# Routing phase re-pipelined: z-row stores issued from the scalar queue, vector operands prepared two tiles ahead, and each group's one-hot and table work split in halves across turns

A Trainium2 kernel in raw Bass, reviewed for correctness before it was run.

## The reference

~~~python
import numpy as np
import jax
import jax.numpy as jnp
def _softmax(x, axis=-1):
    return jax.nn.softmax(x, axis=axis)
def _gelu(x):
    return jax.nn.gelu(x, approximate=True)
def _silu(x):
    return jax.nn.silu(x)
def _sigmoid(x):
    return jax.nn.sigmoid(x)
def _layernorm(x, axis=-1, eps=1e-05):
    m = jnp.mean(x, axis=axis, keepdims=True)
    v = jnp.var(x, axis=axis, keepdims=True)
    return (x - m) / jnp.sqrt(v + eps)
def _scatter_add(tgt, idx, src, axis=0):
    return tgt.at[idx].add(src)
def _segment_sum(src, seg, n):
    return jax.ops.segment_sum(src, seg, n)
kernel_name = 'mk_adaln_ffn_d1_seqx_r4_9cc64b'
def setup_inputs(seed: int=0):
    np.random.seed(seed)
    _w = jnp.asarray
    def _rec_inputs():
        import jax
        import jax.numpy as jnp
        _rk = jax.random.key(seed)
        x = -0.000125 + 0.9999 * jax.random.normal(jax.random.fold_in(_rk, 1), (64, 64, 512), jnp.float32)
        _lenS = 64 - jax.random.randint(jax.random.fold_in(_rk, 7), (64,), 0, max(1, 64 // 4) + 1, jnp.int32)
        _lenS2 = 64 - jax.random.randint(jax.random.fold_in(_rk, 8), (64,), 0, max(1, 64 // 4) + 1, jnp.int32)
        itok_B_0_7 = jax.random.randint(jax.random.fold_in(_rk, 11), (64,), 0, 8, jnp.int32)
        fside_8xS_0 = -0.00162727 + 0.0609077 * jax.random.normal(jax.random.fold_in(_rk, 12), (8, 64), jnp.float32)
        return (x, itok_B_0_7, fside_8xS_0)
    x, itok_B_0_7, fside_8xS_0 = _rec_inputs()
    def _L0_cond_setup():
        import jax, jax.numpy as jnp
        import numpy as np
        B, C, T = (64, 64, 512)
        D, N = (64, 8)
        key = jax.random.key(seed)
        k_x, k_s, k_w, k_b = jax.random.split(key, 4)
        scale = 1.0 / np.sqrt(C)
        x = jax.random.normal(k_x, (B, C, T), dtype=jnp.float32)
        subjects = jax.random.randint(k_s, (B,), 0, N, dtype=jnp.int64)
        weights = jax.random.normal(k_w, (N, C, D), dtype=jnp.float32) * scale
        bias = jax.random.normal(k_b, (N, D), dtype=jnp.float32) * scale
        return {'x': x, 'subjects': subjects, 'weights': weights, 'bias': bias}
    _L0_cond_all = _L0_cond_setup()
    _L0_cond_in = {k: v for k, v in _L0_cond_all.items() if k in ('weights',)}
    del _L0_cond_all
    def _L0_ffn_setup():
        import jax, jax.numpy as jnp
        import numpy as np
        TOP_K = 2
        EPS = 1e-06
        key = jax.random.key(seed)
        ks = jax.random.split(key, 5)
        B, S, D, E = (4, 512, 512, 8)
        sd = 1.0 / np.sqrt(D)
        return {'x': jax.random.normal(ks[0], (B, S, D), jnp.float32), 'router_w': jax.random.normal(ks[1], (D, E), jnp.float32) * sd, 'router_b': jnp.zeros((E,), jnp.float32), 'expert_w': jax.random.normal(ks[2], (E, D, D), jnp.float32) * sd, 'expert_b': jnp.zeros((E, D), jnp.float32), 'proj_w': jax.random.normal(ks[3], (D, D), jnp.float32) * sd, 'proj_b': jnp.zeros((D,), jnp.float32), 'norm_w': jnp.ones((D,), jnp.float32)}
    _L0_ffn_all = _L0_ffn_setup()
    _L0_ffn_in = {k: v for k, v in _L0_ffn_all.items() if k in ('router_w', 'router_b', 'expert_w', 'expert_b', 'proj_w', 'proj_b', 'norm_w')}
    del _L0_ffn_all
    return {'x': x, 'itok_B_0_7': itok_B_0_7, 'fside_8xS_0': fside_8xS_0, 'L0_cond_weights': _L0_cond_in['weights'], 'L0_ffn_router_w': _L0_ffn_in['router_w'], 'L0_ffn_router_b': _L0_ffn_in['router_b'], 'L0_ffn_expert_w': _L0_ffn_in['expert_w'], 'L0_ffn_expert_b': _L0_ffn_in['expert_b'], 'L0_ffn_proj_w': _L0_ffn_in['proj_w'], 'L0_ffn_proj_b': _L0_ffn_in['proj_b'], 'L0_ffn_norm_w': _L0_ffn_in['norm_w']}
def reference(x, itok_B_0_7, fside_8xS_0, L0_cond_weights, L0_ffn_router_w, L0_ffn_router_b, L0_ffn_expert_w, L0_ffn_expert_b, L0_ffn_proj_w, L0_ffn_proj_b, L0_ffn_norm_w):
    import jax
    import jax.numpy as jnp
    def _L0_cond_ref(x, subjects, weights, bias):
        import jax, jax.numpy as jnp
        import numpy as np
        B, C, T = (64, 64, 512)
        D, N = (64, 8)
        w = weights[subjects]
        b = bias[subjects]
        out = jnp.einsum('bct,bcd->bdt', x, w)
        out = out + b[:, :, None]
        return out
    def _L0_ffn_ref(x, router_w, router_b, expert_w, expert_b, proj_w, proj_b, norm_w):
        import jax, jax.numpy as jnp
        import numpy as np
        TOP_K = 2
        EPS = 1e-06
        B, S, D = x.shape
        E = router_b.shape[0]
        logits = jnp.einsum('bsd,de->bse', x, router_w) + router_b
        topk_vals, topk_idx = jax.lax.top_k(logits, TOP_K)
        topk_w = jax.nn.softmax(topk_vals, axis=-1)
        full_w = jnp.sum(jax.nn.one_hot(topk_idx, E, dtype=x.dtype) * topk_w[..., None], axis=-2)
        xf = x.reshape(-1, D)
        h = jnp.einsum('td,edf->etf', xf, expert_w) + expert_b[:, None, :]
        expert_out = jax.nn.silu(h)
        combined = jnp.einsum('etf,te->tf', expert_out, full_w.reshape(-1, E)).reshape(B, S, D)
        out = jnp.einsum('bsd,df->bsf', combined, proj_w) + proj_b
        y = x + out
        rms = jnp.sqrt(jnp.mean(y * y, axis=-1, keepdims=True) + EPS)
        return norm_w * (y / rms)
    x = x + _L0_ffn_ref(_L0_cond_ref(x, itok_B_0_7, L0_cond_weights, fside_8xS_0), L0_ffn_router_w, L0_ffn_router_b, L0_ffn_expert_w, L0_ffn_expert_b, L0_ffn_proj_w, L0_ffn_proj_b, L0_ffn_norm_w)
    return x
_drawn_inputs = setup_inputs
def setup_inputs(seed=0):
    import zlib
    import numpy as np
    out = dict(_drawn_inputs(seed))
    spreads = {'L0_ffn_router_b': (0.0, 0.1),
     'L0_ffn_expert_b': (0.0, 0.1),
     'L0_ffn_proj_b': (0.0, 0.1),
     'L0_ffn_norm_w': (1.0, 0.2)}
    factors = {}
    for name, (base, spread) in spreads.items():
        noise = np.random.default_rng([zlib.crc32(name.encode()), seed]).standard_normal(out[name].shape)
        drawn = base * np.exp(spread * noise) if base else spread * noise
        out[name] = jnp.asarray(drawn.astype(out[name].dtype))
    for name, factor in factors.items():
        out[name] = (out[name] * factor).astype(out[name].dtype)
    return out
~~~

## The kernel before

This version passed the check below.

Parts that the change does not touch are left out, as marked.

~~~python
from contextlib import ExitStack
import concourse.bass as bass
from concourse import mybir
F32 = mybir.dt.float32
F32R = mybir.dt.float32r
F16 = mybir.dt.float16
BF16 = mybir.dt.bfloat16
I32 = mybir.dt.int32
U32 = mybir.dt.uint32
ALU = mybir.AluOpType
ACT = mybir.ActivationFunctionType
AX = mybir.AxisListType
P = 128
TOP_K = 2
RING = 4
LOG_P = 7
EPS = 1e-6
def run_tiles(eng, n, body, lead=1):
    for t in range(lead * RING):
        body(t, t % RING, t // RING)
    turns = (n - 1) // RING
    with eng.Fori(lead, turns) as turn:
        for s in range(RING):
            body(turn * RING + s, s, turn)
    for t in range(turns * RING, n):
        body(t, t % RING, turns)
def held_values(nc, eng, table, first, n, most):
    return nc.values_load_multi_w_load_instructions(table[0:1, bass.ds(first, n)], engines=[eng.engine],
                                                    min_val=0, max_val=most)[1]
def from_tile(t, k):
    return not isinstance(t, int) or t >= k
def adaln_moe_ffn(nc, x, subject, side, cond_w, router_w, router_b, expert_w, expert_b, proj_w, proj_b, norm_w, out):
    B, C, T = x.shape
    E, _, D = cond_w.shape
    assert B * D % P == 0 and 2 * C == P and 2 * D == P and side.shape == (E, D)
    NT = B * D // P
    KC = T // P
    assert KC == RING and E == NT // RING == 8 and T == 512
    AHEAD = RING - 1
    SLOT_TILES = TOP_K * NT + E - 1
    LOCAL = NT
    NC = E * LOCAL
    assert SLOT_TILES % RING == RING - 1
    SHIFT_LOCAL = LOCAL.bit_length() - 1
    W_EXPERT = KC * T
    SHIFT_W, SHIFT_B = W_EXPERT.bit_length() - 1, T.bit_length() - 1
    MID = NT * P // 2
# ... lines 48 to 50 left out
    z_dram = nc.dram_tensor("z_rows", [NT * P, T], F32).ap()
    y_dram = nc.dram_tensor("expert_rows", [SLOT_TILES * P, T], F32).ap()
    base = (nc.sbuf_base + 63) // 64 * 64
    top = [base]
    def sb(name, shape, dt, at=None):
        size = 1
        for n in shape[1:]:
# ... lines 58 to 74 left out
    X_RAW, Z_ROW, Z_T, W_RAW, Z_SLOT, Y_SLOT = 0, 4, 8, 10, 0, 4
# ... lines 76 to 158 left out
    with ExitStack() as ctx:
        bank = [ctx.enter_context(nc.psum_tensor(f"bank{i}", [P, T], F32)) for i in range(8)]
# ... lines 161 to 164 left out
        def sem(name):
            return ctx.enter_context(nc.semaphore(name))
        x_loaded = [sem(f"x_loaded{s}") for s in range(RING)]
        w_loaded = [sem(f"w_loaded{s}") for s in range(RING)]
        z_stored = [sem(f"z_stored{s}") for s in range(RING)]
        zg_loaded = [sem(f"zg_loaded{s}") for s in range(RING)]
        y_stored = [sem(f"y_stored{s}") for s in range(RING)]
# ... lines 172 to 178 left out
        cw_hi_done, cw_ready, bias_ready = (sem(n) for n in ("cw_hi_done", "cw_ready", "bias_ready"))
        bd_ready, x_hi_done, x_split = sem("bd_ready"), sem("x_hi_done"), sem("x_split")
        z_mm, z_ready, zt_mm, zt_ready, logit_mm = (sem(n) for n in ("z_mm", "z_ready", "zt_mm", "zt_ready", "logit_mm"))
        w_hi_done, w_lo_done = sem("w_hi_done"), sem("w_lo_done")
        logit_copied, chosen_ready, rank_mm, rank_read = (
            sem(n) for n in ("logit_copied", "chosen_ready", "rank_mm", "rank_read"))
        onehot_ready, table_mm = sem("onehot_ready"), sem("table_mm")
        dve_step = sem("dve_step")
        onehot_step, tail_step = sem("onehot_step"), sem("tail_step")
        sum_ready, count_mm, table_read, tiles_known, rows_known = (
            sem(n) for n in ("sum_ready", "count_mm", "table_read", "tiles_known", "rows_known"))
        gate_exp, gates_ready = sem("gate_exp"), sem("gates_ready")
        p_hi_done, p_lo_done = sem("p_hi_done"), sem("p_lo_done")
        idx_ready, g_tr, g_hi_done, g_split, h_mm, h_read, y_ready = (
            sem(n) for n in ("idx_ready", "g_tr", "g_hi_done", "g_split", "h_mm", "h_read", "y_ready"))
        idx2_ready, ca_done, c_done, c_tr, c_hi_done, c_split, o_mm, pb_step, yv_done, ssq_done, rms_done, rinv_done, n_done, o_done = (
            sem(n) for n in ("idx2_ready", "ca_done", "c_done", "c_tr", "c_hi_done", "c_split", "o_mm", "pb_step",
                             "yv_done", "ssq_done", "rms_done", "rinv_done", "n_done", "o_done"))
        passed_pool, passed_dve = sem("passed_pool"), sem("passed_dve")
        block = ctx.enter_context(nc.Block())
        @block.sync
        def _(sp):
            for half in range(2):
                sp.dma_start(cw_raw[half * C:(half + 1) * C, :, :], cond_w.rearrange("e c d -> c e d")).then_inc(cw_loaded, 16)
            sp.dma_start(subj[:, :], subject.partition_broadcast(P)).then_inc(subj_loaded, 16)
            with nc.allow_non_contiguous_dma("8 x 64 side table, turned on its way in"):
                for half in range(2):
                    sp.dma_start(side_t[half * D:(half + 1) * D, :], side.rearrange("e d -> d e")).then_inc(small_loaded, 16)
            sp.dma_start(rw[:, :, :], router_w.rearrange("(c k) e -> k c e", k=P)).then_inc(small_loaded, 16)
            sp.dma_start(rb[:, :], router_b.partition_broadcast(P)).then_inc(small_loaded, 16)
            def store_z(t, s, turn):
                sp.wait_ge(z_ready, t + 1)
                sp.dma_start(z_dram[bass.ds(t * P, P), :], rows[:, Z_ROW + s, :]).then_inc(z_stored[s], 16)
            def routing(t, s, turn):
                if from_tile(t, RING):
                    sp.wait_ge(x_split, t - RING + 1)
                sp.dma_start(rows[:, X_RAW + s, :], x_rows[bass.ds(t * P, P), :]).then_inc(x_loaded[s], 16)
                if from_tile(t, RING):
                    sp.wait_ge(w_lo_done, t - RING + 1)
                sp.dma_start(rows[:, W_RAW + s, :], w_rows[bass.ds(t * P, P), :]).then_inc(w_loaded[s], 16)
                if from_tile(t, 3):
                    store_z(t - 3, (s + 1) % RING, None)
            run_tiles(sp, NT, routing)
            for t in range(NT - 3, NT):
                store_z(t, t % RING, None)
            for s in range(RING):
                sp.wait_ge(w_lo_done, NT - RING + s + 1)
                sp.dma_start(rows[:, W_RAW + s, :], proj_w[s * P:(s + 1) * P, :]).then_inc(w_loaded[s], 16)
            sp.wait_ge(z_mm, NT)
            sp.dma_start(eb_all[:, :], expert_b.rearrange("e f -> (e f)").partition_broadcast(P)).then_inc(eb_loaded, 16)
            def store_y(t, s, turn):
                sp.wait_ge(y_ready, t + 1)
                sp.dma_start(y_dram[bass.ds(t * P, P), :], rows[:, Y_SLOT + s, :]).then_inc(y_stored[s], 16)
            run_tiles(sp, SLOT_TILES, store_y)
            sp.wait_ge(h_mm, SLOT_TILES)
            sp.dma_start(pb_two[:, :], proj_b.partition_broadcast(2)).then_inc(pn_loaded, 16)
            sp.dma_start(nw_all[:, :], norm_w.partition_broadcast(P)).then_inc(pn_loaded, 16)
            def store_o(t, s):
                sp.wait_ge(o_done, t + 1)
                sp.dma_start(out_rows[bass.ds(t * P, P), :], o_row[:, s, :]).then_inc(o_stored[s], 16)
            def output(t, s, turn):
                if from_tile(t, RING):
                    sp.wait_ge(o_done, t - RING + 1)
                sp.dma_start(z_res[:, s, :], z_dram[bass.ds(t * P, P), :]).then_inc(xz_loaded[s], 16)
                sp.dma_start(x_res[:, s, :], x_rows[bass.ds(t * P, P), :]).then_inc(xz_loaded[s], 16)
                if from_tile(t, RING):
                    store_o(t - RING, s)
            run_tiles(sp, NT, output)
            for t in range(NT - RING, NT):
                store_o(t, t % RING)
            for s in range(RING):
                sp.wait_ge(o_stored[s], 16 * (NT // RING))
        @block.gpsimd
        def _(pool):
# ... lines 253 to 281 left out
            for s in range(RING):
                pool.wait_ge(z_stored[s], 16 * (NT // RING))
            pool.wait_ge(x_split, NT)
            pool.wait_ge(tiles_known, 1)
            pool.wait_ge(table_read, 1)
            combos = []
            def gather(t, s, turn):
                if s == 0:
                    combos[:] = held_values(nc, pool, combo_i, t, min(RING, SLOT_TILES - t) if isinstance(t, int) else RING, NC - 1)
                if from_tile(t, RING):
                    pool.wait_ge(zg_loaded[s], 16 * turn)
                    pool.wait_ge(g_tr, t - RING + 1)
                    waited()
                g.tensor_copy(idx_ring[:, s:s + 1], token_of[:, bass.ds(combos[s], 1)]).then_inc(idx_ready, 1)
                pool.wait_ge(idx_ready, t + 1)
                waited()
                g.indirect_dma_start(rows[:, Z_SLOT + s, :], None, z_dram[:, :],
                                     bass.IndirectOffsetOnAxis(idx_ring[:, s:s + 1], 0)).then_inc(zg_loaded[s], 16)
            run_tiles(pool, SLOT_TILES, gather)
            for s in range(RING):
# ... lines 302 to 304 left out
            LAG = RING + 1
# ... lines 306 to 308 left out
            def output(t, s, turn):
                if from_tile(t, RING):
# ... lines 311 to 313 left out
                    waited()
                g.tensor_copy(idx2_ring[:, s, :], slot_row[:, bass.ds(t, 1), :].rearrange("p t k -> p (t k)")).then_inc(idx2_ready, 1)
                pool.wait_ge(idx2_ready, t + 1)
                waited()
                for k, (dst, loaded) in enumerate(((ya, ya_loaded), (yb, yb_loaded))):
                    g.indirect_dma_start(dst[:, s, :], None, y_dram[:, :],
                                         bass.IndirectOffsetOnAxis(idx2_ring[:, s, k:k + 1], 0)).then_inc(loaded[s], 16)
                if from_tile(t, LAG):
                    add_x(t - LAG, (s - LAG) % RING)
            run_tiles(pool, NT, output, lead=2)
            for t in range(NT - LAG, NT):
                add_x(t, t % RING)
        @block.scalar
        def _(act):
            a = nc.scalar
            act.wait_ge(cw_loaded, 32)
            a.activation(cw_parts[:, :, 0, :], cw_raw[:, :, :], ACT.Copy).then_inc(cw_hi_done, 1)
            act.wait_ge(bias_ready, 1)
            def x_hi_part(t, s, turn):
                act.wait_ge(x_loaded[s], 16 * (turn + 1))
                if from_tile(t, RING):
                    act.wait_ge(z_mm, t - RING + 1)
                a.activation(x_hi[:, s, :], rows[:, X_RAW + s, :], ACT.Copy).then_inc(x_hi_done, 1)
            def turned(t, s):
                act.wait_ge(zt_mm, t + 1)
                if from_tile(t, 2):
                    act.wait_ge(logit_mm, t - 1)
                a.activation(rows[:, Z_T + s % 2, :], ps_zt[s % 2][:, :], ACT.Copy).then_inc(zt_ready, 1)
            for t in range(AHEAD):
                x_hi_part(t, t, 0)
            def routing(t, s, turn):
                if not isinstance(t, int) or t + AHEAD < NT:
                    x_hi_part(t + AHEAD, (s + AHEAD) % RING, turn + (s + AHEAD) // RING)
                act.wait_ge(z_mm, t + 1)
                if from_tile(t, RING):
                    act.wait_ge(z_stored[s], 16 * turn)
                    act.wait_ge(zt_mm, t - RING + 1)
                a.activation(rows[:, Z_ROW + s, :], ps_z[s % 2][:, :], ACT.Identity,
                             bias=bias[:, bass.ds(t, 1)]).then_inc(z_ready, 1)
                act.wait_ge(w_loaded[s], 16 * (turn + 1))
                a.activation(w_hi[:, bass.ds(t * T, T)], rows[:, W_RAW + s, :], ACT.Copy).then_inc(w_hi_done, 1)
                turned(t, s)
            run_tiles(act, NT, routing)
            act.wait_ge(dve_step, NT // RING * 9)
            a.activation(gates[:, :, 1], gap[:, :], ACT.Exp).then_inc(gate_exp, 1)
            act.wait_ge(table_mm, RING * TOP_K + NT * TOP_K)
            act.wait_ge(x_split, NT)
            for s in range(RING):
                act.wait_ge(w_loaded[s], 16 * (NT // RING + 1))
                a.activation(p_hi[:, s * T:(s + 1) * T], rows[:, W_RAW + s, :], ACT.Copy).then_inc(p_hi_done, 1)
            def silu(t, s):
                act.wait_ge(h_read, t + 1)
                a.activation(rows[:, Y_SLOT + s, :], rows[:, Y_SLOT + s, :], ACT.Silu).then_inc(y_ready, 1)
            def expert(t, s, turn):
                act.wait_ge(g_tr, t + 1)
                if from_tile(t, 2):
                    act.wait_ge(h_mm, t - 1)
                a.activation(part_hi[:, s % 2, :], ps_gt[s % 2][:, :], ACT.Copy).then_inc(g_hi_done, 1)
                if from_tile(t, 1):
                    silu(t - 1, (s + 3) % RING)
            run_tiles(act, SLOT_TILES, expert)
            silu(SLOT_TILES - 1, (SLOT_TILES - 1) % RING)
            act.wait_ge(h_mm, SLOT_TILES)
            act.wait_ge(gates_ready, 1)
            def scale_a(t, s, turn):
                act.wait_ge(ya_loaded[s], 16 * (turn + 1))
                if from_tile(t, 2):
                    act.wait_ge(c_tr, t - 1)
                a.activation(comb[:, s % 2, :], ya[:, s, :], ACT.Copy,
                             scale=gates[:, bass.ds(t, 1), 0]).then_inc(ca_done, 1)
            def rms_of(t, s):
                act.wait_ge(yv_done, t + 1)
                a.activation(junk[:, :], yv[:, s % 2, :], ACT.Square, accum_out=ssq[:, s:s + 1]).then_inc(ssq_done, 1)
                act.wait_ge(ssq_done, t + 1)
                a.activation(rms[:, s:s + 1], ssq[:, s:s + 1], ACT.Sqrt, bias=eps_c[:, :], scale=1.0 / T).then_inc(rms_done, 1)
            scale_a(0, 0, 0)
            def output(t, s, turn):
                if not (isinstance(t, int) and t == NT - 1):
                    scale_a(t + 1, (s + 1) % RING, turn + (s + 1) // RING)
                act.wait_ge(c_tr, t + 1)
                if from_tile(t, 2):
                    act.wait_ge(o_mm, t - 1)
                a.activation(part_hi[:, s % 2, :], ps_ct[s % 2][:, :], ACT.Copy).then_inc(c_hi_done, 1)
                if from_tile(t, 1):
                    rms_of(t - 1, (s + 3) % RING)
            run_tiles(act, NT, output)
            rms_of(NT - 1, (NT - 1) % RING)
        @block.vector
        def _(dve):
# ... lines 403 to 406 left out
            dve.wait_ge(cw_hi_done, 1)
            v.tensor_tensor(cw_parts[:, :, 1, :], cw_raw[:, :, :], cw_parts[:, :, 0, :].bitcast(F32),
                            ALU.subtract).then_inc(cw_ready, 2)
            dve.wait_ge(subj_loaded, 16)
            v.tensor_copy(subj_f[:, :], subj[:, :]).then_inc(chain0, 1)
            dve.wait_ge(chain0, 1)
            dve.wait_ge(consts_ready, 10)
            for half in range(2):
                lane = slice(half * D, (half + 1) * D)
                mine = subj_f.rearrange("p (t h) -> p h t", h=2)[lane, half, :]
                v.tensor_tensor(bias_sel[lane, :, :], mine.unsqueeze(2).to_broadcast([D, NT, E]),
                                iota_e[lane, :].unsqueeze(1).to_broadcast([D, NT, E]), ALU.is_equal).then_inc(chain0, 1)
            dve.wait_ge(chain0, 3)
            dve.wait_ge(small_loaded, 64)
# ... lines 421 to 424 left out
            STEPS = 9
            def x_lo_part(t, s):
                dve.wait_ge(x_hi_done, t + 1)
                v.tensor_tensor(x_lo[:, s, :], rows[:, X_RAW + s, :], x_hi[:, s, :].bitcast(F32),
                                ALU.subtract).then_inc(x_split, 1)
            def choose(grp):
                done = grp * STEPS
                dve.wait_ge(logit_mm, (grp + 1) * RING)
                v.tensor_tensor(lg[:, :, :], ps_logit[:, 0:RING * E].rearrange("p (t e) -> p t e", e=E),
                                rb[:, :].unsqueeze(1).to_broadcast([P, RING, E]), ALU.add).then_inc(logit_copied, 1)
                dve.wait_ge(logit_copied, grp + 1)
                waited()
                for j in range(RING):
# ... lines 438 to 443 left out
                m.then_inc(dve_step, 1)
                v.tensor_tensor(gap[:, bass.ds(grp * RING, RING)], v8[:, :, 1], v8[:, :, 0], ALU.subtract).then_inc(dve_step, 1)
                dve.wait_ge(dve_step, done + 3)
                v.tensor_copy(idx_f[:, :, :], i8[:, :, 0:TOP_K]).then_inc(dve_step, 1)
                dve.wait_ge(dve_step, done + 4)
                v.tensor_tensor(oh_all[:, bass.ds(grp * RING, RING), :, :],
                                idx_f[:, :, :].unsqueeze(3).to_broadcast([P, RING, TOP_K, E]),
                                iota_e[:, :].unsqueeze(1).unsqueeze(1).to_broadcast([P, RING, TOP_K, E]),
                                ALU.is_equal).then_inc(dve_step, 1)
                dve.wait_ge(dve_step, done + 5)
                oh = oh_all[:, bass.ds(grp * RING, RING), :, :]
                v.tensor_tensor(chosen[:, 1:1 + RING, :], oh[:, :, 0, :], oh[:, :, 1, :], ALU.add).then_inc(chosen_ready, 1)
            def place(grp):
                done = grp * STEPS
                dve.wait_ge(rank_mm, grp + 1)
                v.tensor_tensor(rank_sel[:, :, :, :], oh_all[:, bass.ds(grp * RING, RING), :, :],
                                ps_rank[:, 0:RING * E].rearrange("p (t e) -> p t e", e=E).unsqueeze(2).to_broadcast([P, RING, TOP_K, E]),
                                ALU.mult).then_inc(rank_read, 1)
                v.tensor_reduce(chosen_sum[:, :], chosen[:, :, :].rearrange("p t e -> p e t"), AX.X, ALU.add).then_inc(dve_step, 1)
                dve.wait_ge(rank_read, grp + 1)
                v.tensor_reduce(rank_all[:, bass.ds(grp * RING, RING), :], rank_sel[:, :, :, :], AX.X, ALU.add).then_inc(dve_step, 1)
                dve.wait_ge(dve_step, done + 7)
                v.tensor_copy(chosen[:, 0, :], chosen_sum[:, :]).then_inc(sum_ready, 1)
                v.tensor_copy(rank_i[:, :, :], rank_all[:, bass.ds(grp * RING, RING), :]).then_inc(dve_step, 1)
                dve.wait_ge(dve_step, done + 8)
                v.tensor_scalar(slot_i[:, :, :], rank_i[:, :, :], P - 1, None, ALU.bitwise_and)
                m = v.tensor_scalar(local_i[:, :, :], rank_i[:, :, :], LOG_P, None, ALU.arith_shift_right)
                m.then_inc(dve_step, 1)
                dve.wait_ge(dve_step, done + 9)
            def one_hots(grp):
                v.tensor_copy(slot_f[:, :, :], slot_i[:, :, :]).then_inc(onehot_step, 1)
                v.scalar_tensor_tensor(combo_f[:, :, :], idx_f[:, :, :], float(LOCAL), local_i[:, :, :],
                                       ALU.mult, ALU.add).then_inc(onehot_step, 1)
                dve.wait_ge(onehot_step, 2 * (grp + 1))
                for n in range(RING * TOP_K):
                    j, k = n // TOP_K, n % TOP_K
                    seq = grp * (RING * TOP_K) + n
                    dve.wait_ge(table_mm, seq + 1)
                    v.tensor_scalar(oh_slot[:, n, :], iota_combo[:, 0:P], slot_f[:, j, k:k + 1],
                                    token[:, bass.ds(grp * RING + j, 1)], ALU.is_equal, ALU.mult)
                    v.tensor_scalar(oh_combo[:, n, :], iota_combo[:, :], combo_f[:, j, k:k + 1], None,
                                    ALU.is_equal).then_inc(onehot_ready, 1)
            who = []
            def subject_weights(t, s):
                if from_tile(t, RING):
                    dve.wait_ge(z_mm, t - RING + 1)
                if s == 0:
                    who[:] = held_values(nc, dve, subj, 2 * t, 2 * RING, E - 1)
                for half in range(2):
                    lane = slice(half * C, (half + 1) * C)
                    mine = cw_parts.rearrange("p e h d -> p e (h d)")[lane, bass.ds(who[2 * s + half], 1), :]
                    v.tensor_copy(bd[lane, s, :, half * D:(half + 1) * D],
                                  mine.rearrange("p e (h d) -> p (e h) d", h=2).bitcast(F32)).then_inc(bd_ready, 1)
            dve.wait_ge(cw_ready, 2)
            dve.wait_ge(bd_zero, 1)
            def routing(t, s, turn):
                subject_weights(t, s)
                x_lo_part(t, s)
                if from_tile(t, RING):
                    grp = turn - 1
                    if s == 2:
                        choose(grp)
                    if s == 3:
                        place(grp)
                        one_hots(grp)
            run_tiles(dve, NT, routing)
            last = NT // RING - 1
            choose(last)
            place(last)
            one_hots(last)
            dve.wait_ge(count_mm, 1)
            n_tail = [0]
            def link(ins):
                n_tail[0] += 1
                ins.then_inc(tail_step, 1)
                dve.wait_ge(tail_step, n_tail[0])
            link(v.memset(b_off[:, :], 0))
            link(v.tensor_scalar(cnt_i[:, :], ps_count[:, 0:E], float(P - 1), None, ALU.add))
            link(v.tensor_scalar(tiles_i[:, :], cnt_i[:, :], LOG_P, None, ALU.arith_shift_right))
            link(v.tensor_copy(tiles_f[:, :], tiles_i[:, :]))
            link(v.tensor_tensor_scan(tiles_incl[:, :], tiles_f[:, :], zeros[:, :], 0.0, ALU.add, ALU.add))
            link(v.tensor_scalar(step_e[:, :], tiles_f[:, :], -1.0, float(LOCAL), ALU.mult, ALU.add))
            shape = [1, SLOT_TILES, E]
            link(v.tensor_tensor(passed[:, :, :], tiles_incl[0:1, :].unsqueeze(1).to_broadcast(shape),
                                 iota_t[0:1, :].unsqueeze(2).to_broadcast(shape), ALU.is_le))
            link(v.tensor_tensor(passed[:, :, :], passed[:, :, :], step_e[0:1, :].unsqueeze(1).to_broadcast(shape), ALU.mult))
            link(v.tensor_reduce(combo_row[:, :], passed[:, :, :], AX.X, ALU.add))
            link(v.tensor_tensor(combo_row[:, :], combo_row[:, :], iota_t[0:1, :], ALU.add))
            link(v.tensor_scalar(combo_i[:, :], combo_row[:, :], float(NC - 1), None, ALU.min))
            link(v.tensor_scalar(w_off[:, :], combo_i[:, :], SHIFT_LOCAL, SHIFT_W, ALU.arith_shift_right, ALU.arith_shift_left))
            v.tensor_scalar(b_off[:, 1:1 + SLOT_TILES], combo_i[:, :], SHIFT_LOCAL, SHIFT_B, ALU.arith_shift_right, ALU.arith_shift_left).then_inc(tiles_known, 1)
            dve.wait_ge(table_mm, RING * TOP_K + NT * TOP_K)
            v.tensor_scalar(token_of[:, :], ps_table[:, 0:NC], float(MID), None, ALU.add).then_inc(table_read, 1)
            link(v.tensor_tensor(tiles_excl[:, :], tiles_incl[:, :], tiles_f[:, :], ALU.subtract))
            dve.wait_ge(logit_mm, NT)
# ... lines 539 to 541 left out
            dve.wait_ge(gate_exp, 1)
            link(v.tensor_scalar(gate_den[:, :], gates[:, :, 1], 1.0, None, ALU.add))
            link(v.reciprocal(gates[:, :, 0], gate_den[:, :]))
            v.tensor_tensor(gates[:, :, 1], gates[:, :, 1], gates[:, :, 0], ALU.mult).then_inc(gates_ready, 1)
            for s in range(RING):
                dve.wait_ge(p_hi_done, s + 1)
                v.tensor_tensor(p_lo[:, s * T:(s + 1) * T], rows[:, W_RAW + s, :], p_hi[:, s * T:(s + 1) * T].bitcast(F32),
                                ALU.subtract).then_inc(p_lo_done, 1)
            dve.wait_ge(eb_loaded, 16)
            dve.wait_ge(tiles_known, 1)
            offs = []
            def h_bias(t, s, turn, which):
                dve.wait_ge(h_mm, t + 1)
                if from_tile(t, RING):
                    dve.wait_ge(y_stored[s], 16 * turn)
                v.tensor_tensor(rows[:, Y_SLOT + s, :], ps_h[s % 2][:, :], eb_all[:, bass.ds(which, T)],
                                ALU.add).then_inc(h_read, 1)
            def expert(t, s, turn):
                if s == 0:
                    offs[:] = held_values(nc, dve, b_off, t, RING, (E - 1) * T)
                dve.wait_ge(g_hi_done, t + 1)
                v.tensor_tensor(part_lo[:, s % 2, :], ps_gt[s % 2][:, :], part_hi[:, s % 2, :].bitcast(F32),
# ... lines 564 to 593 left out
            dve.wait_ge(pb_step, 4)
            v.tensor_scalar(pb_two[:, :], pb_two[:, :], ident[0:2, 1:2], None, ALU.mult).then_inc(pb_step, 1)
            dve.wait_ge(pb_step, 5)
            v.scalar_tensor_tensor(pb_parts[0:2, :], pb_hi[:, :].bitcast(F32), ident[0:2, 0:1], pb_two[:, :],
                                   ALU.mult, ALU.add).then_inc(pb_step, 1)
            add_b(0, 0, 0)
            def output(t, s, turn):
                if not (isinstance(t, int) and t == NT - 1):
                    add_b(t + 1, (s + 1) % RING, turn + (s + 1) // RING)
                dve.wait_ge(c_hi_done, t + 1)
                v.tensor_tensor(part_lo[:, s % 2, :], ps_ct[s % 2][:, :], part_hi[:, s % 2, :].bitcast(F32),
                                ALU.subtract).then_inc(c_split, 1)
                if from_tile(t, 1):
                    residual(t - 1, (s + 3) % RING, turn if s else turn - 1)
                if from_tile(t, 2):
                    normalise(t - 2, (s + 2) % RING, turn if s >= 2 else turn - 1)
            run_tiles(dve, NT, output, lead=2)
            normalise(NT - 2, (NT - 2) % RING, NT // RING - 1)
            residual(NT - 1, (NT - 1) % RING, NT // RING - 1)
            normalise(NT - 1, (NT - 1) % RING, NT // RING - 1)
        @block.tensor
        def _(pe):
            m = nc.tensor
            def products(dst, lhs_hi, lhs_lo, rhs, start=True):
                n = len(rhs)
                for c in range(n):
                    rhs_hi, rhs_lo = rhs[c]
                    m.matmul(dst, lhs_hi[c], rhs_hi, start=(c == 0 and start), stop=False)
                    m.matmul(dst, lhs_hi[c], rhs_lo, start=False, stop=False)
                    last = m.matmul(dst, lhs_lo[c], rhs_hi, start=False, stop=(c == n - 1))
                return last
            def z_product(t, s):
                pe.wait_ge(x_split, t + 1)
                pe.wait_ge(bd_ready, 2 * (t + 1))
                if from_tile(t, 2):
                    pe.wait_ge(z_ready, t - 1)
                products(ps_z[s % 2][:, :], [bd[:, s, 0, :]], [bd[:, s, 1, :]],
                         [(x_hi[:, s, :], x_lo[:, s, :])]).then_inc(z_mm, 1)
            def ranks(grp):
                pe.wait_ge(chosen_ready, grp + 1)
                pe.wait_ge(sum_ready, grp + 1)
                dst = ps_rank[:, 0:RING * E]
                m.matmul(dst, tri[:, :], chosen[:, 1:1 + RING, :].rearrange("p t e -> p (t e)"), start=True, stop=False)
                for j in range(RING):
                    n = RING - j
                    last = m.matmul(ps_rank[:, j * E:RING * E].rearrange("p (t e) -> p t e", e=E), ones[:, :],
                                    chosen[:, j, :].unsqueeze(1).to_broadcast([P, n, E]), start=False, stop=(j == RING - 1))
                last.then_inc(rank_mm, 1)
            def table(grp):
                for n in range(RING * TOP_K):
                    seq = grp * (RING * TOP_K) + n
                    pe.wait_ge(onehot_ready, seq + 1)
                    final = isinstance(grp, int) and grp == NT // RING - 1 and n == RING * TOP_K - 1
                    m.matmul(ps_table[:, 0:NC], oh_slot[:, n, :], oh_combo[:, n, :], start=False, stop=final,
                             skip_group_check=True).then_inc(table_mm, 1)
            pe.wait_ge(consts_ready, 10)
            pe.wait_ge(small_loaded, 64)
            z_product(0, 0)
            m.matmul(ps_table[:, 0:NC], zeros_16[:, :], iota_combo[:, :], start=True, stop=False,
                     skip_group_check=True).then_inc(table_mm, RING * TOP_K)
            def routing(t, s, turn):
                if not (isinstance(t, int) and t == NT - 1):
                    z_product(t + 1, (s + 1) % RING)
                pe.wait_ge(z_ready, t + 1)
                if from_tile(t, 2):
                    pe.wait_ge(zt_ready, t - 1)
                for c in range(KC):
                    tr = m.transpose(ps_zt[s % 2][:, c * P:(c + 1) * P], rows[:, Z_ROW + s, c * P:(c + 1) * P], ident[:, :])
                tr.then_inc(zt_mm, 1)
                if s == 2 and from_tile(t, RING):
                    ranks(turn - 1)
                if s == 3 and from_tile(t, RING):
                    table(turn - 1)
                if from_tile(t, 1):
                    logits(t - 1, (s + 3) % RING, turn)
            def logits(t, s, turn):
                pe.wait_ge(zt_ready, t + 1)
                if s == 0 and from_tile(t, RING - 1):
                    pe.wait_ge(logit_copied, turn)
                for c in range(KC):
                    mm = m.matmul(ps_logit[:, s * E:(s + 1) * E], rows[:, Z_T + s % 2, c * P:(c + 1) * P], rw[:, c, :],
                                  start=(c == 0), stop=(c == KC - 1))
                mm.then_inc(logit_mm, 1)
            run_tiles(pe, NT, routing)
            logits(NT - 1, (NT - 1) % RING, NT // RING - 1)
            last = NT // RING - 1
            ranks(last)
            pe.wait_ge(sum_ready, last + 2)
            m.matmul(ps_count[:, 0:E], ones[:, :], chosen[:, 0, :], start=True, stop=True).then_inc(count_mm, 1)
            table(last)
            pe.wait_ge(w_lo_done, NT)
            pe.wait_ge(tiles_known, 1)
            def turn_rows(t, s, turn):
                pe.wait_ge(zg_loaded[s], 16 * (turn + 1))
                if from_tile(t, 2):
                    pe.wait_ge(g_split, t - 1)
                for c in range(KC):
                    tr = m.transpose(ps_gt[s % 2][:, c * P:(c + 1) * P], rows[:, Z_SLOT + s, c * P:(c + 1) * P], ident[:, :])
                tr.then_inc(g_tr, 1)
            ats = []
            turn_rows(0, 0, 0)
            def expert(t, s, turn):
                if not (isinstance(t, int) and t == SLOT_TILES - 1):
                    turn_rows(t + 1, (s + 1) % RING, turn + (s + 1) // RING)
                if s == 0:
                    ats[:] = held_values(nc, pe, w_off, t, min(RING, SLOT_TILES - t) if isinstance(t, int) else RING,
                                         (E - 1) * W_EXPERT)
                at = ats[s]
                pe.wait_ge(g_split, t + 1)
                if from_tile(t, 2):
                    pe.wait_ge(h_read, t - 1)
                cols = [slice(c * P, (c + 1) * P) for c in range(KC)]
                products(ps_h[s % 2][:, :], [part_hi[:, s % 2, c] for c in cols], [part_lo[:, s % 2, c] for c in cols],
                         [(w_hi[:, bass.ds(at + c * T, T)], w_lo[:, bass.ds(at + c * T, T)]) for c in range(KC)]).then_inc(h_mm, 1)
            run_tiles(pe, SLOT_TILES, expert)
            pe.wait_ge(p_lo_done, KC)
            def turn_comb(t, s):
                pe.wait_ge(c_done, t + 1)
                if from_tile(t, 2):
                    pe.wait_ge(c_split, t - 1)
                for c in range(KC):
                    tr = m.transpose(ps_ct[s % 2][:, c * P:(c + 1) * P], comb[:, s % 2, c * P:(c + 1) * P], ident[:, :])
                tr.then_inc(c_tr, 1)
            turn_comb(0, 0)
            pe.wait_ge(pb_step, 6)
            def output(t, s, turn):
                if not (isinstance(t, int) and t == NT - 1):
                    turn_comb(t + 1, (s + 1) % RING)
                pe.wait_ge(c_split, t + 1)
                if from_tile(t, 2):
                    pe.wait_ge(yv_done, t - 1)
                cols = [slice(c * P, (c + 1) * P) for c in range(KC)]
                m.matmul(ps_o[s % 2][:, :], ones_r[:, :], pb_parts[:, :], start=True, stop=False)
                products(ps_o[s % 2][:, :], [part_hi[:, s % 2, c] for c in cols], [part_lo[:, s % 2, c] for c in cols],
                         [(p_hi[:, c * T:(c + 1) * T], p_lo[:, c * T:(c + 1) * T]) for c in range(KC)], start=False).then_inc(o_mm, 1)
            run_tiles(pe, NT, output)
_INS = ['x', 'itok_B_0_7', 'fside_8xS_0', 'L0_cond_weights', 'L0_ffn_router_w', 'L0_ffn_router_b', 'L0_ffn_expert_w',
        'L0_ffn_expert_b', 'L0_ffn_proj_w', 'L0_ffn_proj_b', 'L0_ffn_norm_w']
_OUTS = [((64, 64, 512), 'float32')]
def kernel(**inputs):
# ... lines 734 to 739 left out
    for name in _INS:
        a = _np.ascontiguousarray(inputs[name])
        arrays[f"in_{name}_dram"] = a
        args.append(nc.dram_tensor(f"in_{name}_dram", a.shape, _mybir.dt.from_np(a.dtype), kind="ExternalInput").ap())
    for i, (shape, dtype) in enumerate(_OUTS):
        dt = _mybir.dt.from_np(_np.dtype(dtype))
        args.append(nc.dram_tensor(f"out_{i}_dram", shape, dt, kind="ExternalOutput").ap())
# ... lines 747 to 751 left out
~~~

## The change

The routing phase should stall less. The scalar engine, which produces each z row, now also issues that row's store, so the sync queue only streams x and expert-weight loads. The vector engine builds the block-diagonal weights and the low part of x two tiles ahead. It also spreads each group's choose, place and one-hot work over four tiles, with the one-hots and their table matmuls cut into two halves of four that run on into the next turn.

~~~diff
--- before.py
+++ after.py
@@ -205,23 +205,16 @@
                 for half in range(2):
                     sp.dma_start(side_t[half * D:(half + 1) * D, :], side.rearrange("e d -> d e")).then_inc(small_loaded, 16)
             sp.dma_start(rw[:, :, :], router_w.rearrange("(c k) e -> k c e", k=P)).then_inc(small_loaded, 16)
             sp.dma_start(rb[:, :], router_b.partition_broadcast(P)).then_inc(small_loaded, 16)
-            def store_z(t, s, turn):
-                sp.wait_ge(z_ready, t + 1)
-                sp.dma_start(z_dram[bass.ds(t * P, P), :], rows[:, Z_ROW + s, :]).then_inc(z_stored[s], 16)
             def routing(t, s, turn):
                 if from_tile(t, RING):
                     sp.wait_ge(x_split, t - RING + 1)
                 sp.dma_start(rows[:, X_RAW + s, :], x_rows[bass.ds(t * P, P), :]).then_inc(x_loaded[s], 16)
                 if from_tile(t, RING):
                     sp.wait_ge(w_lo_done, t - RING + 1)
                 sp.dma_start(rows[:, W_RAW + s, :], w_rows[bass.ds(t * P, P), :]).then_inc(w_loaded[s], 16)
-                if from_tile(t, 3):
-                    store_z(t - 3, (s + 1) % RING, None)
             run_tiles(sp, NT, routing)
-            for t in range(NT - 3, NT):
-                store_z(t, t % RING, None)
             for s in range(RING):
                 sp.wait_ge(w_lo_done, NT - RING + s + 1)
                 sp.dma_start(rows[:, W_RAW + s, :], proj_w[s * P:(s + 1) * P, :]).then_inc(w_loaded[s], 16)
             sp.wait_ge(z_mm, NT)
@@ -351,8 +344,10 @@
                 a.activation(rows[:, Z_ROW + s, :], ps_z[s % 2][:, :], ACT.Identity,
                              bias=bias[:, bass.ds(t, 1)]).then_inc(z_ready, 1)
                 act.wait_ge(w_loaded[s], 16 * (turn + 1))
                 a.activation(w_hi[:, bass.ds(t * T, T)], rows[:, W_RAW + s, :], ACT.Copy).then_inc(w_hi_done, 1)
+                act.wait_ge(z_ready, t + 1)
+                act.dma_start(z_dram[bass.ds(t * P, P), :], rows[:, Z_ROW + s, :]).then_inc(z_stored[s], 16)
                 turned(t, s)
             run_tiles(act, NT, routing)
             act.wait_ge(dve_step, NT // RING * 9)
             a.activation(gates[:, :, 1], gap[:, :], ACT.Exp).then_inc(gate_exp, 1)
@@ -469,49 +464,61 @@
                 v.tensor_scalar(slot_i[:, :, :], rank_i[:, :, :], P - 1, None, ALU.bitwise_and)
                 m = v.tensor_scalar(local_i[:, :, :], rank_i[:, :, :], LOG_P, None, ALU.arith_shift_right)
                 m.then_inc(dve_step, 1)
                 dve.wait_ge(dve_step, done + 9)
-            def one_hots(grp):
                 v.tensor_copy(slot_f[:, :, :], slot_i[:, :, :]).then_inc(onehot_step, 1)
                 v.scalar_tensor_tensor(combo_f[:, :, :], idx_f[:, :, :], float(LOCAL), local_i[:, :, :],
                                        ALU.mult, ALU.add).then_inc(onehot_step, 1)
-                dve.wait_ge(onehot_step, 2 * (grp + 1))
-                for n in range(RING * TOP_K):
+            def one_hots(grp, first):
+                if first == 0:
+                    dve.wait_ge(onehot_step, 2 * (grp + 1))
+                for n in range(first, first + HALF):
                     j, k = n // TOP_K, n % TOP_K
                     seq = grp * (RING * TOP_K) + n
                     dve.wait_ge(table_mm, seq + 1)
                     v.tensor_scalar(oh_slot[:, n, :], iota_combo[:, 0:P], slot_f[:, j, k:k + 1],
                                     token[:, bass.ds(grp * RING + j, 1)], ALU.is_equal, ALU.mult)
                     v.tensor_scalar(oh_combo[:, n, :], iota_combo[:, :], combo_f[:, j, k:k + 1], None,
                                     ALU.is_equal).then_inc(onehot_ready, 1)
             who = []
-            def subject_weights(t, s):
+            def subject_weights(t, s, mine):
                 if from_tile(t, RING):
                     dve.wait_ge(z_mm, t - RING + 1)
-                if s == 0:
-                    who[:] = held_values(nc, dve, subj, 2 * t, 2 * RING, E - 1)
                 for half in range(2):
                     lane = slice(half * C, (half + 1) * C)
-                    mine = cw_parts.rearrange("p e h d -> p e (h d)")[lane, bass.ds(who[2 * s + half], 1), :]
+                    weights = cw_parts.rearrange("p e h d -> p e (h d)")[lane, bass.ds(mine[half], 1), :]
                     v.tensor_copy(bd[lane, s, :, half * D:(half + 1) * D],
-                                  mine.rearrange("p e (h d) -> p (e h) d", h=2).bitcast(F32)).then_inc(bd_ready, 1)
+                                  weights.rearrange("p e (h d) -> p (e h) d", h=2).bitcast(F32)).then_inc(bd_ready, 1)
             dve.wait_ge(cw_ready, 2)
             dve.wait_ge(bd_zero, 1)
+            def operands(t, s, subjects):
+                subject_weights(t, s, subjects)
+                x_lo_part(t, s)
+            HALF = RING * TOP_K // 2
+            who[:] = held_values(nc, dve, subj, 0, 4, E - 1)
+            operands(0, 0, who[0:2])
+            operands(1, 1, who[2:4])
             def routing(t, s, turn):
-                subject_weights(t, s)
-                x_lo_part(t, s)
-                if from_tile(t, RING):
-                    grp = turn - 1
+                if s == 0:
+                    who[:] = held_values(nc, dve, subj, 2 * t + 4, min(2 * RING, B - 2 * t - 4) if isinstance(t, int) else 2 * RING, E - 1)
+                if not isinstance(t, int) or t + 2 < NT:
+                    operands(t + 2, (s + 2) % RING, who[2 * s:2 * s + 2])
+                if s == 0 and from_tile(t, 2 * RING):
+                    one_hots(turn - 2, HALF)
+                if from_tile(t, RING):
+                    if s == 1:
+                        choose(turn - 1)
                     if s == 2:
-                        choose(grp)
+                        place(turn - 1)
                     if s == 3:
-                        place(grp)
-                        one_hots(grp)
-            run_tiles(dve, NT, routing)
+                        one_hots(turn - 1, 0)
+            run_tiles(dve, NT, routing, lead=2)
             last = NT // RING - 1
+            one_hots(last - 1, HALF)
             choose(last)
             place(last)
-            one_hots(last)
+            one_hots(last, 0)
+            one_hots(last, HALF)
             dve.wait_ge(count_mm, 1)
             n_tail = [0]
             def link(ins):
                 n_tail[0] += 1
@@ -638,10 +645,10 @@
                     n = RING - j
                     last = m.matmul(ps_rank[:, j * E:RING * E].rearrange("p (t e) -> p t e", e=E), ones[:, :],
                                     chosen[:, j, :].unsqueeze(1).to_broadcast([P, n, E]), start=False, stop=(j == RING - 1))
                 last.then_inc(rank_mm, 1)
-            def table(grp):
-                for n in range(RING * TOP_K):
+            def table(grp, first):
+                for n in range(first, first + RING * TOP_K // 2):
                     seq = grp * (RING * TOP_K) + n
                     pe.wait_ge(onehot_ready, seq + 1)
                     final = isinstance(grp, int) and grp == NT // RING - 1 and n == RING * TOP_K - 1
                     m.matmul(ps_table[:, 0:NC], oh_slot[:, n, :], oh_combo[:, n, :], start=False, stop=final,
@@ -659,12 +666,14 @@
                     pe.wait_ge(zt_ready, t - 1)
                 for c in range(KC):
                     tr = m.transpose(ps_zt[s % 2][:, c * P:(c + 1) * P], rows[:, Z_ROW + s, c * P:(c + 1) * P], ident[:, :])
                 tr.then_inc(zt_mm, 1)
+                if s == 0 and from_tile(t, 2 * RING):
+                    table(turn - 2, 0)
+                if s == 1 and from_tile(t, 2 * RING):
+                    table(turn - 2, RING * TOP_K // 2)
                 if s == 2 and from_tile(t, RING):
                     ranks(turn - 1)
-                if s == 3 and from_tile(t, RING):
-                    table(turn - 1)
                 if from_tile(t, 1):
                     logits(t - 1, (s + 3) % RING, turn)
             def logits(t, s, turn):
                 pe.wait_ge(zt_ready, t + 1)
@@ -673,15 +682,17 @@
                 for c in range(KC):
                     mm = m.matmul(ps_logit[:, s * E:(s + 1) * E], rows[:, Z_T + s % 2, c * P:(c + 1) * P], rw[:, c, :],
                                   start=(c == 0), stop=(c == KC - 1))
                 mm.then_inc(logit_mm, 1)
-            run_tiles(pe, NT, routing)
+            run_tiles(pe, NT, routing, lead=2)
             logits(NT - 1, (NT - 1) % RING, NT // RING - 1)
             last = NT // RING - 1
             ranks(last)
             pe.wait_ge(sum_ready, last + 2)
             m.matmul(ps_count[:, 0:E], ones[:, :], chosen[:, 0, :], start=True, stop=True).then_inc(count_mm, 1)
-            table(last)
+            for grp in (last - 1, last):
+                for first in (0, RING * TOP_K // 2):
+                    table(grp, first)
             pe.wait_ge(w_lo_done, NT)
             pe.wait_ge(tiles_known, 1)
             def turn_rows(t, s, turn):
                 pe.wait_ge(zg_loaded[s], 16 * (turn + 1))
~~~

## The check

The check is the build for the chip, then a run in the instruction-level simulator with its race detector on. The run must end, and the outputs must be finite and agree with the reference within bounds. The ways it can end:

A. it passes
B. a data race: two accesses to the same memory (SBUF, PSUM or DRAM) that nothing orders, a PSUM bank conflict among them
C. a semaphore race: a wait that different increments can meet, or an increment or clear that is not ordered with a wait and can change what the wait sees
D. deadlock or hang: instructions wait on each other for ever, whether the build finds the cycle, the simulator stops, or the run times out
E. NaN or inf turns up in an output or on the way
F. wrong values: finite, but they differ from the reference by more than the check allows
G. a read of memory that was never written or still holds another tile's data, or an access out of bounds
H. the build refuses the kernel: no space, an operand or instruction that the hardware rules do not allow, or a check of the builder such as low-precision accumulation
I. the chip stops the program with an error

## The review, before the run

Sizes: NT = 32, RING = 4, so there are 8 groups. With `lead=2`, `run_tiles` unrolls t = 0..7, loops turns 2..6, then unrolls 28..31. SLOT_TILES = 71.

**z store on the scalar queue.**
- The activation writes `Z_ROW + s`. `act.wait_ge(z_ready, t + 1)` precedes the DMA, so the DMA reads finished data.
- The next writer of the slot, tile t+4, still has `act.wait_ge(z_stored[s], 16 * turn)`. Only one store per semaphore is in flight, and each reaches 128, the value the pool waits for.
- The sync queue later reads `z_dram` into `z_res`. That is ordered by z_stored → pool gather → `zg_loaded` → PE → `h_mm`, so it never relied on both DMAs sharing a queue. The Trainium skill page "DMA: Bandwidth & Descriptors" says a shared queue would give no order anyway.
- The sync engine lost its `z_ready` wait before the `eb_all` load. It still waits for `w_lo_done` 32 and `z_mm` 32. `w_hi` of tile 31 follows the z activation on the scalar engine, so `w_lo_done` should cover it. The `w_lo` code and the overlay map are not shown.

**Subject registers.**
- The prologue loads subjects 0..3 for tiles 0 and 1.
- At s = 0 the load starts at 2t+4, so `who[2*s:2*s+2]` is the pair for tile t+s+2.
- At t = 24 it reads 52..59. At t = 28 the `min` gives 4, for tiles 30 and 31; s = 2 and 3 are skipped.
- `operands` runs 2 + 30 = 32 times, so `x_split` ends at 32 and `bd_ready` at 64.

**bd and x_lo reuse.** Tile u waits `z_mm >= u-3`, the product of tile u-4 in the same slot. `(s + 2) % RING` is the correct slot.

**One-hot halves.**
- Order on the vector engine: `one_hots(g,0)` at turn g+1, s=3; `one_hots(g,HALF)` at turn g+2, s=0; `choose(g+1)` at s=1; `place(g+1)` at s=2.
- `slot_f` and `combo_f` are now overwritten in `place`, after both halves of the previous group have read them.
- `idx_f` is rewritten in `choose(g+1)`, after the `onehot_step` wait in `one_hots(g,0)`. The count is 2 per group against `2 * (grp + 1)`.
- Slot n of `oh_slot` and `oh_combo` waits `table_mm >= 8g+n+1`. With the opening 8, that means the matmul of (g-1, n) has finished.
- All eight groups run once. The tail reaches `one_hots(6,0)`; the epilogue does `one_hots(6,HALF)` and both halves of 7. PE ends with tables 6 and 7, and `table_mm` reaches 72.

**Deadlock.**
- PE `table(T-2,0)` at 4T needs vector tile 4T-1. `table(T-2,4)` at 4T+1 needs vector tile 4T.
- `logits(4T)` at PE 4T+1 needs `choose(T-1)` at vector tile 4T+1. That tile first needs `x_hi_done >= 4T+4`, supplied by scalar tile 4T, whose only wait on the tensor engine there is `z_mm >= 4T`.
- `place(T-1)` needs `ranks` at PE 4T+2. That needs `x_split >= 4T+4`, given at vector tile 4T+1. No cycle.
- At the end, `ranks(7)` and the count precede `table(6)`. `place(7)` needs only `rank_mm`, and `one_hots(7,0)` waits for `table(6,0)`, whose inputs already exist.

**PSUM.** `logits(4T)` still waits `logit_copied`. `table(6)` runs after `sum_ready >= 9`, which follows the rank read. The table's `start=False` chain and its `final` index remain right with the split.

**Python and numerics.** `HALF` is bound before `one_hots` is first called. `from_tile(t, 2 * RING)` is true in the loop, matching `lead=2`. The arithmetic itself is unchanged.

Least trust: the dropped `z_ready` wait ahead of `eb_all`, because the overlay map is unseen. Next is register use on the vector engine, with five subject loads in the code instead of three.

Chances: A 0.88, B 0.04, C 0.01, D 0.02, E 0.005, F 0.015, G 0.01, H 0.015, I 0.005.

Forecast: A.

## The result

The version passed the check.

## Which parts matter

Each of these was run through the same check:

- the change without its part at lines 209 to 211 (from `def store_z(t, s, turn):`) of the kernel before: passed the check

## Why

The check passed, so the new order holds in the simulator. The only run with a part left out keeps the old definition of `store_z`. With its calls gone that definition is dead code, so the run tells nothing about the rest. The slips below are reasoned from code and not run.

**The z store.** The activation writes `rows[:, Z_ROW + s, :]` and raises `z_ready`. `act.wait_ge(z_ready, t + 1)` stands before the store, so the DMA reads a finished row. Tile t+4 reuses the slot and waits `act.wait_ge(z_stored[s], 16 * turn)`, which covers the store of the turn before. Without the `z_ready` wait, program order alone would stand between the activation's write and the DMA's read.

Slots 4 to 7 are also `Y_SLOT`. The pool waits for every `z_stored` before its first gather. `h_bias` writes `Y_SLOT` only behind `zg_loaded`, the transposes and `h_mm`. The same chain orders the later read of `z_dram` into `z_res`.

**The lead.** `from_tile` is always true for a loop tile, so `from_tile(t, 2 * RING)` is honest only if the loop starts at turn 2. `lead=2` on vector and tensor does that: tiles 0 to 7 are unrolled, turns 2 to 6 loop, tiles 28 to 31 are unrolled. With `lead=1` on the tensor engine, turn 1 would emit `table(-1, 0)`. If the negative bounds of its waits, `seq + 1` from -7 to -4, count as met, its matmuls would read one-hots not yet written and raise `table_mm` too early.

**One-hot halves.** `one_hots(turn - 1, 0)` runs at s = 3 and `one_hots(turn - 2, HALF)` at s = 0 of the next turn. `choose` follows at s = 1 and `place` at s = 2. So `slot_f` and `combo_f` are overwritten only after both halves have read them. A second half placed after `place` would have used the next group's slots.

In each half, slot n waits `table_mm >= 8g + n + 1`. The opening matmul gives 8, so from group 1 on this means that matmul (g-1, n) is done. The tables issued from `routing` cover groups 0 to 5, and the lines after `run_tiles` cover 6 and 7. The total is 8 + 64 = 72, as the waits ask.

**Two tiles ahead.** Vector tile t fills slot (t+2) % 4 for tile t+2 and, from t = 2 on, waits `z_mm >= t - 1`, which is the product of tile t-2, the slot's last reader. Two operand calls precede the loop and 30 come from `routing`, so `x_split` ends at 32 and `bd_ready` at 64. At t = 28 the `min` loads the four last subjects.

**No cycle.** On the tensor engine at t = 9, `z_product(10)`, the transposes and the second half of `table` precede `logits(8)`, which waits `logit_copied >= 2`. `choose(1)` gives that on the vector engine at t = 9, after `operands(11)`. That call needs `x_hi_done >= 12`, issued first in scalar tile 8. That first step of scalar tile 8 and the tile 7 before it need no tensor work beyond tensor tile 7. `choose(1)` itself needs `logits(7)`, in tensor tile 8. Every holder is earlier in its stream.

**Not settled by reading.** The sync queue no longer waits on `z_ready` before loading `eb_all`. The passing run reports no race there, but the placement of `eb_all` and the code that raises `w_lo_done` are left out, so which wait protects it stays open.

## On a chip

No chip run is shown, and neither is a timing, so whether the new pipeline is faster is not run. The z hand-over rests on waits for the full increment of 16 per store, which the Trainium skill page "DMA: Bandwidth & Descriptors" gives as the point where all data has landed. The same page says another issuing engine saves only issue time, because all queues run on the same 16 DMA engines.

## The review in hindsight

The forecast was right. The deciding step was tracing the four vector tiles of a turn, so that both one-hot halves come before the next `place`, together with the note that `lead=2` matches `from_tile(t, 2 * RING)`. The tile-by-tile deadlock count also holds.

There is one real gap. For the moved store the review named the next writer of the slot only as "tile t+4". The printed line `X_RAW, Z_ROW, Z_T, W_RAW, Z_SLOT, Y_SLOT = 0, 4, 8, 10, 0, 4` shows that `Y_SLOT` reuses the same four slots. The chain it traced for `z_dram` closes that reuse too, but it did not say so. Its doubt over `eb_all` was fair, since that placement is left out.

## What to carry to other kernels

When a loop body gains work for a group two turns back, check that the unrolled lead is long enough for every engine that does such work, since a guard that is always true for a symbolic tile cannot protect the first trips. When a DMA moves to another issuing engine, list every writer and every reader of its buffers, overlays included, and find the completion wait that orders each. The Trainium skill page "DMA: Bandwidth & Descriptors" states that sharing a queue gives no such order.
